# A change to a kernel

A Trainium2 kernel in raw Bass. Each change is traced through the code before it is run; then its result is given, and at the end why.

## The inputs

From the reference program:

~~~python
kernel_name = 'mk_adaln_attn_ffn_d1_seqx_r4_2ea6de'
~~~

The reference program's inputs, by name, type and shape:

~~~text
x: float32 [8, 256, 1024]
itok_B_0_23: int32 [8]
itok_B_3_7: int32 [8]
L0_cond_W: float32 [1024, 1024]
L0_cond_b: float32 [1024]
L0_cond_lora_As: float32 [32, 1024, 16]
L0_cond_lora_Bs: float32 [32, 16, 1024]
L0_attn_w_q: float32 [1024, 1024]
L0_attn_w_k: float32 [1024, 256]
L0_attn_w_v: float32 [1024, 256]
L0_attn_w_o: float32 [1024, 1024]
L0_cond2_weight: float32 [8, 1024, 1024]
L0_ffn_router_w: float32 [4, 1024]
L0_ffn_A: float32 [4, 16, 1024]
L0_ffn_B: float32 [4, 1024, 16]
~~~

## The kernel

This version passes the check below. Parts that the changes do not touch are left out, as marked.

~~~python
from contextlib import ExitStack
import numpy as np
import concourse.bass as bass
from concourse import mybir
P = 128
B, T, D = 8, 256, 1024
KT = D // P
H, G, HD = 32, 8, 32
HG = H // G
NKV = G * HD
NQKV = D + 2 * NKV
R = 16
LORA_SCALE = 2.0
E = 4
ER = E * R
EC = ER + E
FFN_SCALE = 4.0
T2 = 2 * T
PAIRS = B // 2
ATT_SCALE = float(HD) ** -0.5
F32 = mybir.dt.float32
F32R = mybir.dt.float32r
I32 = mybir.dt.int32
# ... lines 24 to 51 stand in the diff
    w_raw = at("w_raw", [P, KT, D], F32, R1)
# ... lines 53 to 62 stand in the diff
    w_landed = [sem(f"w_landed{k}") for k in range(KT)]
    q_landed = [sem(f"q_landed{k}") for k in range(KT)]
# ... lines 65 to 69 left out
    tile_hi, tile_lo = sem("tile_hi"), sem("tile_lo")
    bp_hi_done, bp_done, bp_stored = sem("bp_hi_done"), sem("bp_done"), sem("bp_stored")
# ... lines 72 to 74 left out
    st.b_used, st.bias_done, st.bp_stored, st.brow_stored = b_used, bias_done, bp_stored, brow_stored
    st.tile_lo, st.bp_done, st.brow_done, st.ones_set = tile_lo, bp_done, brow_done, ones_set
    def by_batch(ap):
        return ap.rearrange("p k b r -> p b k r")
    def bank(j, m):
        return (m + 2 * j) % 8
    def sync(sp, ahead):
# ... lines 82 to 92 left out
        for j in range(CHUNKS):
# ... lines 94 to 98 left out
            else:
                ahead(sp)
# ... lines 101 to 107 stand in the diff
        pool.memset(ones[:], 1.0).then_inc(ones_set, 1)
        pool.wait_ge(idx_landed, 32)
        for b in range(B):
            slot = pool.value_load(idx_sb[0:1, b:b + 1], min_val=0, max_val=31)
            pool.dma_start(bt_raw[:, b], lora_BT[bass.ds(slot, 1)].rearrange("s p k r -> p (s k) r")
                           ).then_inc(bt_landed, 16)
    def scalar(act, ahead):
# ... lines 115 to 117 left out
        for k in range(KT):
            split_q(0, k)
            act.wait_ge(w_landed[k], 16)
            nc.scalar.activation(w_hi[:, k], w_raw[:, k], ACT.Copy).then_inc(w_hi_done, 1)
        act.wait_ge(bt_landed, 16 * B)
        nc.scalar.activation(by_batch(bt_hi[:]), bt_raw[:], ACT.Copy).then_inc(bt_hi_done, 1)
# ... lines 124 to 143 stand in the diff
        def split_q(j, k):
            dve.wait_ge(q_hi_done, KT * j + k + 1)
            dve.tensor_tensor(q_lo[:, k], q_raw[:, k], f(q_hi[:, k]), ALU.subtract).then_inc(q_lo_done, 1)
# ... lines 147 to 166 left out
        dve.tensor_tensor(by_batch(bt_lo[:]), bt_raw[:], by_batch(f(bt_hi[:])), ALU.subtract).then_inc(bt_lo_done, 1)
        dve.wait_ge(id_landed, 16)
        for j in range(CHUNKS):
            accumulate(j)
            if j == CHUNKS - 1:
# ... lines 172 to 187 stand in the diff
    def tensor(pe):
        def first_row_tile():
            for i, (w, q) in enumerate(((w_hi, q_hi), (w_hi, q_lo), (w_lo, q_hi))):
# ... lines 191 to 199 left out
        for j in range(CHUNKS):
# ... lines 201 to 225 left out
            for k in range(KT):
                for i, (b, q) in enumerate(((bt_hi, q_hi), (bt_hi, q_lo), (bt_lo, q_hi))):
                    mm = pe.matmul(psF[:, bank(j, 0)], b[:, k].rearrange("p b r -> p (b r)"), q[:, k],
# ... lines 229 to 232 left out
            pe.wait_ge(tile_lo, KT * j + 2)
            pe.wait_ge(acc_done, 2 * KT * (j + 1))
            pe.matmul(psF[0:2, bank(j, 1)], ones[:, 0:2], acc[:], start=True, stop=True).then_inc(bias_done, 1)
# ... lines 236 to 262 stand in the diff
    for w in WORK[n % STEPS][part] if n < N else []:
        p = n // STEPS + (w[0] == "+")
        u, _, ks = w.lstrip("+").partition(":")
        first, end = (int(v) for v in ks.split("-")) if ks else (0, KT)
        if p < PAIRS:
# ... lines 268 to 283 stand in the diff
    QS = 3
    st = Stage()
# ... lines 286 to 300 stand in the diff
    psP = ctx.enter_context(nc.psum_tensor("psP", [P, 2, 512], F32))
    psS = ctx.enter_context(nc.psum_tensor("psS", [P, 2, 512], F32))
    psT = ctx.enter_context(nc.psum_tensor("psT", [P, 2, 512], F32))
    psO = ctx.enter_context(nc.psum_tensor("psO", [P, 2, T], F32))
    psM = ctx.enter_context(nc.psum_tensor("psM", [P, 512], F32))
    x_landed = [sem(f"x_landed{k}") for k in range(KT)]
# ... lines 307 to 313 stand in the diff
    q_dup = [sem(f"q_dup{j}") for j in range(QS)]
    s_done, s_max = sem("s_done"), sem("s_max")
# ... lines 316 to 319 left out
    sum_done, pv_done, o_copied = sem("sum_done"), sem("pv_done"), sem("o_copied")
    den_landed, rden_done, rden_stored = sem("den_landed"), sem("rden_done"), sem("rden_stored")
    o_stored = [sem(f"o_stored{i}") for i in range(2)]
    st.proj_done, st.proj_act, st.proj_dve, st.s_max = proj_done, proj_act, proj_dve, s_max
    st.exp_done, st.pv_done, st.o_copied, st.o_stored = exp_done, pv_done, o_copied, o_stored
# ... lines 325 to 327 left out
    def where(n):
        s = n % STEPS
# ... lines 330 to 335 stand in the diff
        for i in range(2):
            sp.wait_ge(o_stored[i], 32 * G * (p + 1))
# ... lines 338 to 354 left out
    def split_x_hi(act, p, k):
        act.wait_ge(x_landed[k], 16 * (p + 1))
        nc.scalar.activation(x[:, k, 0], x_raw[:, k, 1], ACT.Copy).then_inc(x_hi_done, 1)
    def split_x_lo(dve, p, k):
        dve.wait_ge(x_hi_done, KT * p + k + 1)
# ... lines 360 to 375 stand in the diff
            load_x(sp, 0, k)
# ... lines 377 to 385 left out
            split_a_lo(dve, 0)
# ... lines 387 to 400 stand in the diff
            elif u[0] == "k":
                sp.dma_start(f(k_stack[32:64, :, 4 * j:4 * j + 4]),
                             f(k_stack[0:32, :, 4 * j:4 * j + 4])).then_inc(k_dup[j], 16)
        def step(n):
# ... lines 405 to 409 left out
            if 1 <= n <= N:
                _, _, c, slot = where(n - 1)
                sp.wait_ge(rows_done, n)
                for part in range(2):
                    sp.dma_start(f(q_stack[96 + part:97 + part, slot, c].rearrange("p h t -> p (h t)")),
                                 nmax_rows[8 * part:8 * part + 8, (n - 1) % 2]).then_inc(rows_landed[(n - 1) % 2], 16)
# ... lines 416 to 422 stand in the diff
                sp.wait_ge(o_copied, n - 2)
                o, b = o_sb[(n - 3) % 2], 2 * po + co
                sp.dma_start(oT[b, :, go], o[:, 0]).then_inc(o_stored[(n - 3) % 2], 16)
                sp.dma_start(den_scratch[b, :, go], o[0:P:HD, 1]).then_inc(o_stored[(n - 3) % 2], 16)
            if p and n < N and s == 5:
# ... lines 428 to 434 stand in the diff
            ahead.sync(sp, n)
        sp.wait_ge(before.bp_stored, 32 * CHUNKS)
        sp.wait_ge(before.brow_stored, 16 * CHUNKS)
# ... lines 438 to 442 left out
    def gpsimd(pool):
        def load_a(p):
            for c in range(2):
                slot = pool.value_load(idx_sb[0:1, 2 * p + c:2 * p + c + 1], min_val=0, max_val=31)
                pool.dma_start(a_raw[:, c], lora_A[bass.ds(slot, 1)].rearrange("s p k r -> p (s k) r")
# ... lines 448 to 454 stand in the diff
        pool.wait_ge(before.bias_done, CHUNKS)
        pool.memset(f(k_stack[96:98]), 1.0).then_inc(filled, 1)
# ... lines 457 to 463 stand in the diff
                if n and hp == 0:
                    pool.wait_ge(pv_done, n)
                heads = slice(hp * T2, (hp + 1) * T2)
# ... lines 467 to 479 stand in the diff
                ins = nc.scalar.activation(to(h), both(psP[32 * h:32 * h + 32, bank(p, u)]), ACT.Copy)
                if h == 1:
                    ins.then_inc(half_hi, 1)
            ins.then_inc(proj_act, 1)
# ... lines 484 to 487 left out
        def copy_q(p, g):
            slot, read_by = (G * p + g) % QS, 2 * (G * p + g - QS) + 1
            if read_by >= 0:
                act.wait_ge(st_done, TILES * (read_by + 1))
            copy_heads(p, f"q{g}", lambda h: q_stack[0:32, slot, :, h])
# ... lines 493 to 506 stand in the diff
            if i == 0 and n:
                act.wait_ge(pv_done, n)
            nc.scalar.activation(probs[:, i % 2, (i // 2) * 512:(i // 2 + 1) * 512], psT[:, i % 2],
                                 ACT.Exp, scale=ATT_SCALE).then_inc(exp_done, 1)
# ... lines 511 to 515 left out
        def step(n):
            p, s = n // STEPS, n % STEPS
            more = n < N and p + 1 < PAIRS
            if 1 <= n <= N:
                act.wait_ge(turned, n)
                nc.scalar.activation(nmax_rows[:, (n - 1) % 2], psM[0:16, 0:P], ACT.Copy).then_inc(rows_done, 1)
            if 2 <= n <= N + 1:
                exp(n - 2, 0)
# ... lines 524 to 533 stand in the diff
                exp(n - 2, 3)
# ... lines 535 to 548 stand in the diff
    def vector(dve):
# ... lines 550 to 568 stand in the diff
                slot = (G * p + j) % QS
                lows(p, u, lambda h: q_stack[32:64, slot, :, h], lambda h: q_stack[0:32, slot, :, h])
        def maxima(n, i):
            hp, qt = i // 2, i % 2
            dve.wait_ge(s_done, TILES * n + i + 1)
            dve.tensor_reduce(nmax[:, n % 2, 2 * hp:2 * hp + 2, qt], psS[:, i % 2].rearrange("p (h k) -> p h k", h=2),
                              AX.X, ALU.max, negate=True).then_inc(s_max, 1)
        def split_maxima(n):
# ... lines 577 to 580 left out
            dve.tensor_tensor(nmax_parts[:, n % 2, 8:16], flat, f(nmax_parts[:, n % 2, 0:8]),
                              ALU.subtract).then_inc(nmax_lo, 1)
        def step(n):
            p, s = n // STEPS, n % STEPS
            more = n < N and p + 1 < PAIRS
            if n < N:
# ... lines 587 to 596 stand in the diff
                maxima(n, 2)
                maxima(n, 3)
                split_maxima(n)
            if p and n < N and s == 6:
# ... lines 601 to 614 stand in the diff
    def tensor(pe):
# ... lines 616 to 646 stand in the diff
            i = BLOCKS.index(u)
            out = psP[:, bank(p, u)]
            for k in range(first, end):
                for n_, (w, part) in enumerate(((0, 0), (0, 1), (1, 0))):
                    mm = pe.matmul(out, wq[:, i, w, k * P:(k + 1) * P], x[:, k, part],
                                   start=(k == 0 and n_ == 0), stop=False)
                if u == "q7":
                    mm.then_inc(x_used, 1)
            if end == KT:
# ... lines 656 to 686 stand in the diff
            if n or i >= 2:
                pe.wait_ge(s_max, TILES * n + i - 1)
            for j in range(2):
                mm = pe.matmul(psS[:, i % 2, j * T:(j + 1) * T], q_stack[0:96, slot, c, 2 * hp + j, qt * P:(qt + 1) * P],
                               k_stack[0:96, c, g], start=True, stop=True)
            mm.then_inc(s_done, 1)
        def scores_t(n, i):
            p, g, c, slot = where(n)
            hp, kt = i // 2, i % 2
# ... lines 696 to 702 left out
        def outputs(n):
            p, g, c, _ = where(n)
            pe.wait_ge(exp_done, TILES * (n + 1))
# ... lines 706 to 715 stand in the diff
                mm = pe.matmul(psO[HD * h:HD * h + HD, 1], ones[:], p_sum[:, h * T:(h + 1) * T], start=True, stop=True)
            mm.then_inc(pv_done, 1)
# ... lines 718 to 722 left out
        def step(n):
# ... lines 724 to 737 left out
            run_work(n, 1)
# ... lines 739 to 748 stand in the diff
    st.sync, st.gpsimd, st.scalar, st.vector, st.tensor = sync, gpsimd, scalar, vector, tensor
    st.load_den, st.invert, st.store_rden = load_den, invert, store_rden
    return st
def finish_stage(nc, sem, at, ctx, wq, id_sb, idx_sb, before, ahead, xT, oT, rden_scratch, Wo, cond2, RA, ffn_B, outT):
    RAW, SPLIT = 4, 2
    ROWS_AT = [[0], [1], [2], [3], [4], [5], [6, 7], []]
    YT = KT // 2
    CH = 11
# ... lines 757 to 773 stand in the diff
    fb_stack = at("fb_stack", [P, D], F32R, R2 + 40960)
    g_t = at("g_t", [P, KT, EC], F32, R2 + 45056)
    mid = at("mid", [P, 2, EC], F32, R2 + 47232)
    shift, gate, losses = (at(name, [P, 2, E], F32, R2 + 51040 + 32 * i) for i, name in enumerate(("shift", "gate", "losses")))
# ... lines 778 to 784 left out
    psY = ctx.enter_context(nc.psum_tensor("psY", [P, 2, 512], F32))
    psX = ctx.enter_context(nc.psum_tensor("psX", [P, 2, 512], F32))
# ... lines 787 to 793 left out
    cond_hi_done, cond_lo_done, cond_used = sem("cond_hi_done"), sem("cond_lo_done"), sem("cond_used")
# ... lines 795 to 802 left out
    gated_hi_done, gated_lo_done = sem("gated_hi_done"), sem("gated_lo_done")
# ... lines 804 to 814 stand in the diff
        sp.wait_ge(before.rden_stored, 16 * (n // 2 + 1))
        for h in range(HG):
            sp.dma_start(rden_land(n % 2)[HD * h:HD * h + HD], rden_scratch[n, h:h + 1].to_broadcast([HD, G, T])
                         ).then_inc(o_landed[n % 2], 16)
        sp.dma_start(o_land(n % 2), oT[n]).then_inc(o_landed[n % 2], 16)
    def load_x(sp, n):
        sp.dma_start(x_sb[:, n % 2], xT[n]).then_inc(x_landed[n % 2], 16)
    def ahead_sync(sp, n):
        s = n - LAST
        for k in WO_LOAD.get(s, ()):
# ... lines 825 to 831 stand in the diff
        if s == 11:
            sp.wait_ge(before.x_used, KT * (PAIRS - 1) + 4)
# ... lines 834 to 840 left out
    def sync(sp):
# ... lines 842 to 860 left out
        store(B - 1)
        sp.wait_ge(stored, 16 * YT * B)
    def load_cond(pool, n, ks):
        slot = pool.value_load(idx_sb[0:1, n:n + 1], min_val=0, max_val=7)
# ... lines 865 to 871 stand in the diff
            load_cond(pool, n, range(RAW, KT) if n == 0 else range(KT))
# ... lines 873 to 882 left out
    def residual(dve, n, m):
# ... lines 884 to 887 left out
        dve.tensor_tensor(x_sb[:, c, m], x_sb[:, c, m], psW[:, m % 2, 0:T], ALU.add).then_inc(x2_done, 1)
    def w_o_tile(pe, n, m, ks):
        out = psW[:, m % 2, 0:T]
        if ks[0] == 0:
# ... lines 892 to 899 stand in the diff
            for i, (w, o) in enumerate(((0, 0), (0, 1), (1, 0))):
                mm = pe.matmul(out, wq[:, k, w, m * P:(m + 1) * P], o_part(n % 2, o)[:, k],
                               start=(k == 0 and i == 0), stop=(k == KT - 1 and i == 2))
        if ks[-1] == KT - 1:
            mm.then_inc(wo_done, 1)
    def cond_row_hi(act, r):
# ... lines 906 to 915 stand in the diff
        pe.wait_ge(cond_lo_done, r + 1)
        if k == 0:
            if n == 0:
                pe.wait_ge(ra_lo_done, 1)
# ... lines 920 to 926 stand in the diff
                               start=(k == 0 and i == 0), stop=(k == KT - 1 and i == 2))
        mm.then_inc(cond_used, 1)
# ... lines 929 to 1167 left out
    ahead.sync, ahead.gpsimd, ahead.scalar, ahead.vector = ahead_sync, ahead_gpsimd, ahead_scalar, ahead_vector
    ahead.tensor = ahead_tensor
# ... lines 1170 to 1172 left out
def build(nc, a, outT):
# ... lines 1174 to 1176 left out
    b_scratch = nc.dram_tensor("b_scratch", (2, P, NQKV), F32).ap()
    bb_scratch = nc.dram_tensor("bb_scratch", (2, NQKV), F32).ap()
    with ExitStack() as outer:
        def sem(name):
# ... lines 1181 to 1186 stand in the diff
        nmax = at("nmax", [P, 2, HG, 2], F32, SMALL + 736)
# ... lines 1188 to 1197 stand in the diff
                                  a["RA"], a["ffn_B"], outT)
# ... lines 1199 to 1234 left out
        "xT": tiles(np.swapaxes(x, 1, 2)),
# ... lines 1236 to 1239 left out
        "lora_A": tiles(np.asarray(L0_cond_lora_As)),
        "lora_BT": tiles(np.swapaxes(np.asarray(L0_cond_lora_Bs), 1, 2)),
# ... lines 1242 to 1259 left out
~~~

## The check

Each version is built for the chip and then run in the instruction-level simulator with its race detector on. The run must end, and the outputs must be finite and agree with the reference within bounds. A version can fail by a data race, a semaphore race, a deadlock, NaN or inf, wrong values, a read of memory that it has not written, or a refusal by the build. The simulator fills memory that was never written with NaN and refuses most reads of bytes that still belong to an earlier tile. The race detector takes semaphore waits and drains, with what follows from them, as order. Queue order serves between TensorE's matmuls and transposes, except in the row-tile case below; on another engine it does not order a compute instruction's write after an earlier compute instruction's read, whatever the distance. It also counts as data races, when nothing orders them, two engines on one PSUM bank and 32-partition quadrant, reads included; two matmuls from different row tiles of one tiling mode into one bank and quadrant; and two Pool instructions in which different Q7 cores both read or both write the same 16 partitions, the cores being counted from each operand's start partition. A wait on an engine's compute instruction covers its earlier compute instructions. Most reads of SBUF or PSUM bytes last written under another tensor's name are refused, padding included.

## Change 1, to the kernel above

~~~diff
--- before.py
+++ after.py
@@ -24,28 +24,33 @@
 ACT = mybir.ActivationFunctionType
 ALU = mybir.AluOpType
 AX = mybir.AxisListType
-BLOCKS = ["k0", "q0", "q1", "q2", "v0", "v1", "q3", "k1", "q4", "q5", "q6", "q7"]
+BLOCKS = ["k0", "q0", "q1", "q2", "q3", "k1", "q4", "q5", "q6", "q7", "v0", "v1"]
 NB = len(BLOCKS)
 CHUNKS = 3
 CB = NB // CHUNKS
+VB = BLOCKS.index("v0")
+VC = NKV + 4 * R
+V0 = 2 * R
 def columns(block):
     kind, j = block[0], int(block[1])
     return {"q": 0, "k": D, "v": D + NKV}[kind] + j * P
 def f(ap):
     return ap.bitcast(F32)
 BASE = 16512
-WQ = BASE
-SMALL = WQ + NB * 2 * D * 4
-R0 = SMALL + 1024
+SMALL = BASE
+WQ = SMALL + 1024
+VW = WQ + VB * 2 * D * 4
+E0 = WQ + NB * 2 * D * 4
+R0 = E0 + KT * 4 * R * 4
 R1 = R0 + 32768
-R2 = R1 + 22528
+R2 = R1 + 19968
 class Stage:
     pass
 def placer(nc):
     def at(name, shape, dt, offset):
         return nc.alloc_sbuf_tensor_at(name, shape, dt, offset=offset)
     return at
-def fold_stage(nc, sem, at, ctx, wq, id_sb, idx_sb, ones, W, Wqkv, bias, lora_BT, ident, idx, idx2_sb, idx2,
+def fold_stage(nc, sem, at, ctx, wq, v_hi, v_lo, id_sb, idx_sb, ones, W, Wqkv, bias, lora_BT, ident, idx, idx2_sb, idx2,
                b_scratch, bb_scratch):
     st = Stage()
     w_hi, w_lo = at("w_hi", [P, KT, D], F32R, R0), at("w_lo", [P, KT, D], F32R, R1)
@@ -53,10 +58,11 @@
     q_hi, q_lo = at("q_hi", [P, KT, 512], F32R, R1 + 32768), at("q_lo", [P, KT, 512], F32R, R1 + 49152)
     q_raw = at("q_raw", [P, KT, 512], F32, R1 + 49152)
     bt_hi, bt_lo = at("bt_hi", [P, KT, B, R], F32R, R1 + 65536), at("bt_lo", [P, KT, B, R], F32R, R1 + 69632)
-    bt_raw = at("bt_raw", [P, B, KT, R], F32, R1 + 73728)
-    bp = at("bp", [P, 2, 512], F32R, R1 + 73728)
-    acc = at("acc", [P, 512], F32, R1 + 77824)
-    brow = at("brow", [2, 512], F32R, R1 + 77824)
+    bt_raw = at("bt_raw", [P, B, KT, R], F32, WQ + 8 * 2 * D * 4)
+    bp_early, bp_last = at("bp_early", [P, 2, 512], F32R, WQ + 9 * 2 * D * 4), at("bp_last", [P, 2, 512], F32R, R1 + 61440)
+    bp = [bp_early, bp_early, bp_last]
+    acc = at("acc", [P, 512], F32, R1 + 73728)
+    brow = at("brow", [2, 512], F32R, R1 + 73728)
     bias_sb = at("bias_sb", [P, KT], F32, SMALL + 576)
     psF = ctx.enter_context(nc.psum_tensor("psF", [P, 8, 512], F32))
     idx_landed, id_landed, bias_landed = sem("idx_landed"), sem("id_landed"), sem("bias_landed")
@@ -101,7 +107,7 @@
             cols = slice(j * 512, (j + 1) * 512)
             sp.wait_ge(bp_done, j + 1)
             for part in range(2):
-                sp.dma_start(b_scratch[part, :, cols], f(bp[:, part])).then_inc(bp_stored, 16)
+                sp.dma_start(b_scratch[part, :, cols], f(bp[j][:, part])).then_inc(bp_stored, 16)
             sp.wait_ge(brow_done, j + 1)
             sp.dma_start(bb_scratch[:, cols], f(brow[:])).then_inc(brow_stored, 16)
     def gpsimd(pool):
@@ -124,20 +130,24 @@
         for j in range(CHUNKS):
             if j == CHUNKS - 1:
                 ahead(act, False)
+                act.wait_ge(bp_stored, 32 * j)
             for m in range(KT):
                 act.wait_ge(tile_done, KT * j + m + 1)
-                nc.scalar.activation(wq[:, CB * j:CB * (j + 1), 0, m * P:(m + 1) * P],
-                                     psF[:, bank(j, m)].rearrange("p (u c) -> p u c", u=CB),
-                                     ACT.Copy).then_inc(tile_hi, 1)
+                units = range(CB * j, CB * (j + 1))[:VB - CB * j]
+                ins = nc.scalar.activation(wq[:, units[0]:units[-1] + 1, 0, m * P:(m + 1) * P],
+                                           psF[:, bank(j, m), 0:P * len(units)].rearrange("p (u c) -> p u c", c=P), ACT.Copy)
+                if j == CHUNKS - 1:
+                    ins = nc.scalar.activation(v_hi[:, m, V0:V0 + NKV], psF[:, bank(j, m), P * len(units):512], ACT.Copy)
+                ins.then_inc(tile_hi, 1)
             if j + 1 < CHUNKS:
                 for k in range(KT):
                     split_q(j + 1, k)
             else:
                 ahead(act, True)
             act.wait_ge(b_used, KT * (j + 1))
-            if j:
-                act.wait_ge(bp_stored, 32 * j)
-            nc.scalar.activation(bp[:, 0], psF[:, bank(j, 0)], ACT.Copy).then_inc(bp_hi_done, 1)
+            if j == 1:
+                act.wait_ge(bp_stored, 32)
+            nc.scalar.activation(bp[j][:, 0], psF[:, bank(j, 0)], ACT.Copy).then_inc(bp_hi_done, 1)
             act.wait_ge(bias_done, j + 1)
             nc.scalar.activation(brow[:], psF[0:2, bank(j, 1)], ACT.Copy).then_inc(brow_hi_done, 1)
     def vector(dve, ahead):
@@ -172,16 +182,22 @@
                 ahead(dve, False)
             for m in range(KT):
                 dve.wait_ge(tile_hi, KT * j + m + 1)
-                units, cols = slice(CB * j, CB * (j + 1)), slice(m * P, (m + 1) * P)
-                dve.tensor_tensor(wq[:, units, 1, cols], psF[:, bank(j, m)].rearrange("p (u c) -> p u c", u=CB),
-                                  f(wq[:, units, 0, cols]), ALU.subtract).then_inc(tile_lo, 1)
+                units, cols = range(CB * j, CB * (j + 1))[:VB - CB * j], slice(m * P, (m + 1) * P)
+                u = slice(units[0], units[-1] + 1)
+                ins = dve.tensor_tensor(wq[:, u, 1, cols],
+                                        psF[:, bank(j, m), 0:P * len(units)].rearrange("p (u c) -> p u c", c=P),
+                                        f(wq[:, u, 0, cols]), ALU.subtract)
+                if j == CHUNKS - 1:
+                    ins = dve.tensor_tensor(v_lo[:, m], psF[:, bank(j, m), P * len(units):512],
+                                            f(v_hi[:, m, V0:V0 + NKV]), ALU.subtract)
+                ins.then_inc(tile_lo, 1)
             if j + 1 < CHUNKS:
                 for k in range(KT):
                     split_q(j + 1, k)
             else:
                 ahead(dve, True)
             dve.wait_ge(bp_hi_done, j + 1)
-            dve.tensor_tensor(bp[:, 1], psF[:, bank(j, 0)], f(bp[:, 0]), ALU.subtract).then_inc(bp_done, 1)
+            dve.tensor_tensor(bp[j][:, 1], psF[:, bank(j, 0)], f(bp[j][:, 0]), ALU.subtract).then_inc(bp_done, 1)
             dve.wait_ge(brow_hi_done, j + 1)
             dve.scalar_tensor_tensor(brow[:], f(brow[:]), id_sb[0:2, 1:2], psF[0:2, bank(j, 1)],
                                      ALU.mult, ALU.subtract).then_inc(brow_done, 1)
@@ -236,27 +252,28 @@
     st.sync, st.gpsimd, st.scalar, st.vector, st.tensor = sync, gpsimd, scalar, vector, tensor
     return st
 WORK = [
-    (["v0"], ["q2:0-4"]),
-    (["q2:4-6"], ["q2:6-8"]),
-    (["v1"], ["v2"]),
-    (["v3"], ["q3:0-4"]),
-    (["q3:4-8"], ["k1:0-4"]),
-    (["k1:4-8"], ["q4:0-3"]),
+    (["r0", "r1"], ["q2:0-3"]),
+    (["q2:3-6"], ["q2:6-8"]),
+    (["q3:0-2"], ["q3:2-5"]),
+    (["q3:5-8"], ["k1:0-2"]),
+    (["k1:2-4"], ["k1:4-6"]),
+    (["k1:6-8"], ["q4:0-3"]),
     (["q4:3-6"], ["q4:6-8"]),
     (["q5:0-3"], ["q5:3-5"]),
-    (["q5:5-8"], ["q6:0-3"]),
-    (["q6:3-6"], []),
-    (["q6:6-8"], ["q7:0-3"]),
-    (["q7:3-6"], []),
+    (["q5:5-8"], ["q6:0-2"]),
+    (["q6:2-4"], ["q6:4-6"]),
+    (["q6:6-8"], ["q7:0-2"]),
+    (["q7:2-4"], ["q7:4-6"]),
     (["q7:6-8"], []),
-    (["+u:0-4"], ["+u:4-8"]),
-    (["+k0"], ["+q0"]),
-    (["+q1:0-4"], ["+q1:4-8"]),
+    (["+v0:0-4", "+v1:0-4"], ["+v0:4-8", "+v1:4-8"]),
+    (["+v2", "+v3"], ["+t", "+k0"]),
+    (["+q0"], ["+q1"]),
 ]
-SEQ = ["u", "k0", "q0", "q1", "v0", "q2", "v1", "v2", "v3", "q3", "k1", "q4", "q5", "q6", "q7"]
+SEQ = ["v0", "v1", "v2", "v3", "t", "k0", "q0", "q1", "r0", "r1", "q2", "q3", "k1", "q4", "q5", "q6", "q7"]
 NS = len(SEQ)
-SEQ_DVE = [u for u in SEQ if u[0] != "v"]
-ND = len(SEQ_DVE)
+SEQ_ACT = [u for u in SEQ if u[0] != "r"]
+NA = len(SEQ_ACT)
+SEQ_QK = [u for u in SEQ if u[0] in "qk"]
 STEPS = 2 * G
 N = PAIRS * STEPS
 def work(n, part):
@@ -268,16 +285,11 @@
             yield p, u, first, end
 def finished(n, part):
     return [(p, u) for p, u, _, end in work(n, part) if end == KT]
-def evacuated(n, part):
-    if part:
-        return finished(n, 1)
-    late = [(p, u) for p, u in finished(n - 1, 0) if u == "v0"] if n else []
-    return late + [(p, u) for p, u in finished(n, 0) if u != "v0"]
 def unit(p, u):
     return NS * p + SEQ.index(u)
-def dve_unit(p, u):
-    return ND * p + SEQ_DVE.index(u)
-def attend_stage(nc, sem, at, ctx, wq, id_sb, idx_sb, ones, nmax, nmax_parts, before, ahead, xT, lora_A, b_scratch,
+def act_unit(p, u):
+    return NA * p + SEQ_ACT.index(u)
+def attend_stage(nc, sem, at, ctx, wq, v_hi, v_lo, id_sb, idx_sb, ones, nmax, nmax_parts, before, ahead, xT, lora_A, b_scratch,
                  bb_scratch, oT, den_scratch, rden_scratch):
     KK = 2
     TILES = 4
@@ -286,15 +298,14 @@
     x = at("x_hl", [P, KT, 2, T2], F32R, R0)
     x_raw = at("x_raw", [P, KT, 2, T2], F32, R0)
     p_sum = at("p_sum", [P, HG * T], F32, R1)
-    a_stack = at("a_stack", [P, 2, KT, 4 * R], F32R, R1 + 8192)
-    u_t = at("u_t", [32, T2], F32, R1 + 12288)
-    a_raw = at("a_raw", [P, 2, KT, R], F32, R1 + 12288)
-    u_stack = at("u_stack", [98, T2], F32R, R1 + 14336)
-    b_stack = at("b_stack", [98, NQKV], F32R, R1 + 16384)
+    u_stack = at("u_stack", [98, T2], F32R, R1 + 10240)
+    b_stack = at("b_stack", [98, NQKV], F32R, R1 + 12288)
+    a_raw = at("a_raw", [P, 2, KT, R], F32, R1 + 18432)
+    u_tok = at("u_tok", [P, TILES, 2, R], F32, R1 + 19456)
     k_stack = at("k_stack", [98, 2, G, T], F32R, R2)
     q_stack = at("q_stack", [98, QS, 2, HG, T], F32R, R2 + 16384)
     probs = at("probs", [P, KK, HG * T], F32, R2 + 40960)
-    v_sb = at("v_sb", [P, 2, KK, G, HD], F32, R2 + 49152)
+    v_sb = [at("v_sb0", [P, 2, KK, G, HD], F32, R1 + 6144), at("v_sb1", [P, 2, KK, G, HD], F32, R2 + 49152)]
     nmax_rows = at("nmax_rows", [16, 2, P], F32, R2 + 53248)
     o_sb = [at("o_sb0", [P, 2, T], F32, R1 + 4096), at("o_sb1", [P, 2, T], F32, R2 + 54272)]
     den_sb, rden_sb = at("den_sb", [P, P], F32, R2 + 56320), at("rden_sb", [P, P], F32, R2 + 56832)
@@ -307,7 +318,6 @@
     x_hi_done, x_lo_done, x_used = sem("x_hi_done"), sem("x_lo_done"), sem("x_used")
     a_landed, a_hi_done, a_lo_done = sem("a_landed"), sem("a_hi_done"), sem("a_lo_done")
     filled, b_landed = sem("filled"), sem("b_landed")
-    u_hi_done, u_dup_done, u_lo_done = sem("u_hi_done"), sem("u_dup_done"), sem("u_lo_done")
     proj_done, proj_act, proj_dve = sem("proj_done"), sem("proj_act"), sem("proj_dve")
     half_hi = sem("half_hi")
     k_dup = [sem(f"k_dup{j}") for j in range(2)]
@@ -330,6 +340,9 @@
         return n // STEPS, s // 2, s % 2, (n // 2) % QS
     def bank(p, u):
         return unit(p, u) % 2
+    def factor(c, low):
+        i = (NKV + V0 + low * R) if c == 0 else (1 - low) * R
+        return slice(i, i + R)
     def pair_rows(scratch, p):
         return scratch[2 * p:2 * p + 2].rearrange("b h g t -> (b h g t)").rearrange("(p i) -> p i", i=P)
     def load_den(sp, p):
@@ -360,16 +373,15 @@
         dve.tensor_tensor(x[:, k, 1], x_raw[:, k, 1], f(x[:, k, 0]), ALU.subtract).then_inc(x_lo_done, 1)
     def split_a_hi(act, p):
         act.wait_ge(a_landed, 32 * (p + 1))
-        if p == 0:
-            act.wait_ge(filled, 1)
+        if p:
+            act.wait_ge(proj_done, unit(p - 1, "v3") + 1)
         for c in range(2):
-            ins = nc.scalar.activation(a_stack[:, c, :, c * R:(c + 1) * R], a_raw[:, c], ACT.Copy)
+            ins = nc.scalar.activation(v_hi[:, :, factor(c, 0)], a_raw[:, c], ACT.Copy)
         ins.then_inc(a_hi_done, 1)
     def split_a_lo(dve, p):
         dve.wait_ge(a_hi_done, p + 1)
         for c in range(2):
-            ins = dve.tensor_tensor(a_stack[:, c, :, (2 + c) * R:(3 + c) * R], a_raw[:, c],
-                                    f(a_stack[:, c, :, c * R:(c + 1) * R]), ALU.subtract)
+            ins = dve.tensor_tensor(v_hi[:, :, factor(c, 1)], a_raw[:, c], f(v_hi[:, :, factor(c, 0)]), ALU.subtract)
         ins.then_inc(a_lo_done, 1)
     def ahead_sync(sp):
         for k in range(KT):
@@ -387,14 +399,14 @@
     def sync(sp):
         def load_b(p):
             if p:
-                sp.wait_ge(proj_done, unit(p, "u"))
+                sp.wait_ge(proj_done, unit(p, "v0"))
             for part, row in ((0, 0), (1, 32), (0, 64)):
                 sp.dma_start(f(b_stack[row:row + 32]), b_scratch[part, 32 * p:32 * p + 32]).then_inc(b_landed, 16)
             sp.dma_start(f(b_stack[96:98]), bb_scratch).then_inc(b_landed, 16)
         def double(p, u):
             j = int(u[1:] or 0)
             if u[0] in "qk":
-                sp.wait_ge(proj_act, unit(p, u) + 1)
+                sp.wait_ge(proj_act, act_unit(p, u) + 1)
             if u[0] == "q":
                 slot = (G * p + j) % QS
                 sp.dma_start(f(q_stack[64:96, slot]), f(q_stack[0:32, slot])).then_inc(q_dup[slot], 16)
@@ -416,7 +428,7 @@
             if more and s == 11:
                 for k in range(3, 6):
                     load_x(sp, p + 1, k)
-            for unit_ in evacuated(n, 0):
+            for unit_ in finished(n, 0):
                 double(*unit_)
             if n >= 3:
                 po, go, co, _ = where(n - 3)
@@ -428,7 +440,7 @@
                 load_den(sp, p - 1)
             if p and n < N and s == 7:
                 store_rden(sp, p - 1)
-            for unit_ in evacuated(n, 1):
+            for unit_ in finished(n, 1):
                 double(*unit_)
             if more and s == 13:
                 load_b(p + 1)
@@ -448,7 +460,7 @@
                                ).then_inc(a_landed, 16)
         pool.wait_ge(before.w_used, 6)
         load_a(0)
-        pool.memset(f(a_stack[:]), 0.0).then_inc(filled, 1)
+        pool.memset(u_tok[:], 0.0).then_inc(filled, 1)
         pool.wait_ge(filled, 1)
         pool.memset(f(u_stack[96:98]), -1.0).then_inc(filled, 1)
         pool.wait_ge(filled, 2)
@@ -457,7 +469,7 @@
         for n in range(N):
             p, s = n // STEPS, n % STEPS
             if s == 1 and p + 1 < PAIRS:
-                pool.wait_ge(u_lo_done, p + 1)
+                pool.wait_ge(a_lo_done, p + 1)
                 load_a(p + 1)
             for hp in range(2):
                 pool.wait_ge(exp_done, TILES * n + 2 * hp + 2)
@@ -467,13 +479,10 @@
                 pool.tensor_tensor(p_sum[:, heads], probs[:, 0, heads], probs[:, 1, heads], ALU.add).then_inc(sum_done, 1)
             ahead.gpsimd(pool, n + 2)
     def scalar(act):
-        def copy_u(p):
-            act.wait_ge(proj_done, unit(p, "u") + 1)
-            nc.scalar.activation(u_t[:], psP[32:64, bank(p, "u")], ACT.Copy).then_inc(proj_act, 1)
-            act.wait_ge(proj_dve, dve_unit(p, "u") + 1)
-            nc.scalar.activation(u_stack[0:32], u_t[:], ACT.Copy, scale=LORA_SCALE).then_inc(u_hi_done, 1)
-            act.wait_ge(u_hi_done, p + 1)
-            nc.scalar.activation(u_stack[32:64], f(u_stack[0:32]), ACT.Copy).then_inc(u_dup_done, 1)
+        def copy_t(p):
+            act.wait_ge(proj_done, unit(p, "t") + 1)
+            nc.scalar.activation(u_stack[0:32], psP[0:32, bank(p, "t")], ACT.Copy, scale=LORA_SCALE)
+            nc.scalar.activation(u_stack[32:64], psP[0:32, bank(p, "t")], ACT.Copy, scale=LORA_SCALE).then_inc(proj_act, 1)
         def copy_heads(p, u, to):
             act.wait_ge(proj_done, unit(p, u) + 1)
             for h in range(HG):
@@ -493,14 +502,15 @@
         def copy_v(p, t):
             c = t // 2
             act.wait_ge(proj_done, unit(p, f"v{t}") + 1)
-            if p:
-                act.wait_ge(pv_done, STEPS * p + c - 1)
-            nc.scalar.activation(v_sb[:, c, t % 2], psP[:, bank(p, f"v{t}"), 0:NKV].rearrange("p (g d) -> p g d", g=G),
+            if p >= 2:
+                act.wait_ge(pv_done, STEPS * (p - 1))
+            nc.scalar.activation(v_sb[p % 2][:, c, t % 2],
+                                 psP[:, bank(p, f"v{t}"), c * V0:c * V0 + NKV].rearrange("p (g d) -> p g d", g=G),
                                  ACT.Copy).then_inc(proj_act, 1)
         def evacuate(p, u):
-            if u == "u":
-                copy_u(p)
-            else:
+            if u == "t":
+                copy_t(p)
+            elif u[0] != "r":
                 {"k": copy_k, "q": copy_q, "v": copy_v}[u[0]](p, int(u[1]))
         def exp(n, i):
             act.wait_ge(st_done, TILES * n + i + 1)
@@ -524,10 +534,10 @@
                 exp(n - 2, 1)
             if n >= 3:
                 copy_o(n - 3)
-            for unit_ in evacuated(n, 0):
+            for unit_ in finished(n, 0):
                 evacuate(*unit_)
-            for unit_ in evacuated(n, 1):
-                if unit_[1][0] == "v":
+            for unit_ in finished(n, 1):
+                if unit_[1][0] in "vt":
                     evacuate(*unit_)
             if 2 <= n <= N + 1:
                 exp(n - 2, 2)
@@ -535,14 +545,14 @@
             if more and s == 9:
                 split_a_hi(act, p + 1)
             if more:
-                for k in {11: range(0, 6), 12: range(6, KT)}.get(s, ()):
+                for k in {11: range(0, 3), 12: range(3, KT)}.get(s, ()):
                     split_x_hi(act, p + 1, k)
-            for unit_ in evacuated(n, 1):
-                if unit_[1][0] != "v":
+            for unit_ in finished(n, 1):
+                if unit_[1][0] not in "vt":
                     evacuate(*unit_)
             ahead.scalar(act, n)
         act.wait_ge(filled, 3)
-        for u in ("u", "k0", "q0", "q1"):
+        for u in ("v0", "v1", "v2", "v3", "t", "k0", "q0", "q1"):
             evacuate(0, u)
         for n in range(N + 3):
             step(n)
@@ -550,19 +560,29 @@
         def lows(p, u, to, hi):
             for h in range(HG):
                 if h == 0:
-                    dve.wait_ge(half_hi, 10 * p + [v for v in SEQ if v[0] in "qk"].index(u) + 1)
+                    dve.wait_ge(half_hi, len(SEQ_QK) * p + SEQ_QK.index(u) + 1)
                 if h == 2:
-                    dve.wait_ge(proj_act, unit(p, u) + 1)
+                    dve.wait_ge(proj_act, act_unit(p, u) + 1)
                 ins = dve.tensor_tensor(to(h), both(psP[32 * h:32 * h + 32, bank(p, u)]), f(hi(h)), ALU.subtract)
             ins.then_inc(proj_dve, 1)
         def evacuate(p, u):
             j = int(u[1:] or 0)
-            if u == "u":
-                dve.wait_ge(proj_act, unit(p, "u") + 1)
-                dve.tensor_tensor(u_t[:], psP[0:32, bank(p, "u")], u_t[:], ALU.add).then_inc(proj_dve, 1)
-                dve.wait_ge(u_hi_done, p + 1)
-                dve.scalar_tensor_tensor(u_stack[64:96], u_t[:], LORA_SCALE, f(u_stack[0:32]),
-                                         ALU.mult, ALU.subtract).then_inc(u_lo_done, 1)
+            if u[0] == "v":
+                c, rows = j // 2, NKV * (1 - j // 2)
+                dve.wait_ge(proj_act, act_unit(p, u) + 1)
+                if p and j == 0:
+                    dve.wait_ge(proj_done, unit(p - 1, "t") + 1)
+                dve.tensor_reduce(u_tok[:, j, c], psP[:, bank(p, u), rows:rows + 2 * R].rearrange("p (h r) -> p r h", h=2),
+                                  AX.X, ALU.add).then_inc(proj_dve, 1)
+            elif u == "t":
+                dve.wait_ge(proj_act, act_unit(p, "t") + 1)
+                dve.scalar_tensor_tensor(u_stack[64:96], psP[0:32, bank(p, u)], LORA_SCALE, f(u_stack[0:32]),
+                                         ALU.mult, ALU.subtract).then_inc(proj_dve, 1)
+            elif u[0] == "r":
+                values = v_sb[p % 2][:, j].rearrange("p k g d -> p (k g d)")
+                dve.wait_ge(proj_done, unit(p, u) + 1)
+                dve.wait_ge(proj_act, act_unit(p, f"v{2 * j + 1}") + 1)
+                dve.tensor_tensor(values, values, psP[:, bank(p, u)], ALU.add).then_inc(proj_dve, 1)
             elif u[0] == "k":
                 lows(p, u, lambda i: k_stack[64:96, :, 4 * j + i], lambda i: k_stack[0:32, :, 4 * j + i])
             elif u[0] == "q":
@@ -587,10 +607,13 @@
                 maxima(n, 0)
                 maxima(n, 1)
             if more:
-                for k in {12: range(0, 6), 13: range(6, KT)}.get(s, ()):
+                for k in {12: range(0, 3), 13: range(3, KT)}.get(s, ()):
                     split_x_lo(dve, p + 1, k)
-            for unit_ in evacuated(n - 1, 1) if n else [(0, "q1")]:
-                if unit_[1] != "u":
+            for unit_ in finished(n - 1, 1) if n else [(0, "q1")]:
+                if unit_[1][0] in "qk":
+                    evacuate(*unit_)
+            for unit_ in finished(n, 0):
+                if unit_[1][0] not in "qk":
                     evacuate(*unit_)
             ahead.vector(dve, n, 0)
             if n < N:
@@ -601,14 +624,15 @@
                 invert(dve, p - 1)
             if more and s == 9:
                 split_a_lo(dve, p + 1)
-            for unit_ in evacuated(n, 0):
-                evacuate(*unit_)
-            for unit_ in evacuated(n, 1):
-                if unit_[1] == "u":
+            for unit_ in finished(n, 0):
+                if unit_[1][0] in "qk":
+                    evacuate(*unit_)
+            for unit_ in finished(n, 1):
+                if unit_[1][0] not in "qk":
                     evacuate(*unit_)
             ahead.vector(dve, n, 1)
         dve.wait_ge(filled, 3)
-        for u in ("u", "k0", "q0"):
+        for u in ("v0", "v1", "v2", "v3", "t", "k0", "q0"):
             evacuate(0, u)
         for n in range(N + 3):
             step(n)
@@ -616,31 +640,23 @@
         def free(p, u):
             i = unit(p, u) - 2
             if i >= 0:
-                pe.wait_ge(proj_act, i + 1)
                 q, v = i // NS, SEQ[i % NS]
-                if v in SEQ_DVE:
-                    pe.wait_ge(proj_dve, dve_unit(q, v) + 1)
+                if v in SEQ_ACT:
+                    pe.wait_ge(proj_act, act_unit(q, v) + 1)
+                pe.wait_ge(proj_dve, i + 1)
             else:
                 pe.wait_ge(before.tile_lo, CHUNKS * KT)
-        def project_u(p, first, end):
-            if first == 0:
-                free(p, "u")
-                pe.wait_ge(a_lo_done, p + 1)
-            out = psP[0:64, bank(p, "u")]
-            for k in range(first, end):
-                pe.wait_ge(x_lo_done, KT * p + k + 1)
-                for c in range(2):
-                    cols = slice(c * T, (c + 1) * T)
-                    pe.matmul(out[:, cols], a_stack[:, c, k], x[:, k, 0, cols], start=(k == 0 and c == 0), stop=False,
-                              skip_group_check=True)
-                    mm = pe.matmul(out[0:32, cols], a_stack[:, c, k, 0:32], x[:, k, 1, cols], start=False,
-                                   stop=(k == KT - 1), skip_group_check=True)
-            if end == KT:
-                mm.then_inc(proj_done, 1)
+        def turn_rows(p):
+            free(p, "t")
+            pe.wait_ge(proj_dve, unit(p, "v3") + 1)
+            for t in range(TILES):
+                mm = pe.transpose(psP[0:32, bank(p, "t"), t * P:(t + 1) * P],
+                                  u_tok[:, t].rearrange("p c r -> p (c r)"), id_sb[:])
+            mm.then_inc(proj_done, 1)
         def low_rank_ready(p):
             pe.wait_ge(b_landed, 64 * (p + 1))
-            pe.wait_ge(u_dup_done, p + 1)
-            pe.wait_ge(u_lo_done, p + 1)
+            pe.wait_ge(proj_act, act_unit(p, "t") + 1)
+            pe.wait_ge(proj_dve, unit(p, "t") + 1)
         def project(p, u, first, end):
             if first == 0:
                 free(p, u)
@@ -656,31 +672,53 @@
                 if u == "k0":
                     low_rank_ready(p)
                 pe.matmul(out, b_stack[:, i * P:(i + 1) * P], u_stack[:], start=False, stop=True).then_inc(proj_done, 1)
-        def project_v(p, t):
-            free(p, f"v{t}")
-            i = BLOCKS.index("v0")
-            out, toks = psP[:, bank(p, f"v{t}"), 0:NKV], slice(t * P, (t + 1) * P)
-            for k in range(KT):
-                for n_, (w, part) in enumerate(((0, 0), (0, 1), (1, 0))):
-                    pe.matmul(out, x[:, k, part, toks], wq[:, i:i + 2, w, k * P:(k + 1) * P],
-                              start=(k == 0 and n_ == 0), stop=False)
-            pe.matmul(out, u_stack[:, toks], b_stack[:, i * P:(i + 2) * P], start=False, stop=True).then_inc(proj_done, 1)
+        def project_v(p, t, first, end):
+            c, toks = t // 2, slice(t * P, (t + 1) * P)
+            if first == 0:
+                free(p, f"v{t}")
+                if t == 0:
+                    pe.wait_ge(a_lo_done, p + 1)
+            out = psP[:, bank(p, f"v{t}")]
+            hi_rows, lo_rows, lo_out = ((slice(V0, VC), slice(V0, VC - R), slice(0, NKV + R)) if c == 0 else
+                                        (slice(0, VC - V0), slice(R, VC - V0), slice(R, NKV + V0)))
+            for k in range(first, end):
+                if t == 0:
+                    pe.wait_ge(x_lo_done, KT * p + k + 1)
+                pe.matmul(out[:, 0:NKV + V0], x[:, k, 0, toks], v_hi[:, k, hi_rows], start=(k == 0), stop=False,
+                          skip_group_check=True)
+                pe.matmul(out[:, lo_out], x[:, k, 1, toks], v_hi[:, k, lo_rows], start=False, stop=False,
+                          skip_group_check=True)
+                mm = pe.matmul(out[:, c * V0:c * V0 + NKV], x[:, k, 0, toks], v_lo[:, k], start=False, stop=(k == KT - 1),
+                               skip_group_check=True)
+            if end == KT:
+                mm.then_inc(proj_done, 1)
+        def low_rank_v(p, c):
+            free(p, f"r{c}")
+            for t in range(2):
+                toks = slice(c * T + t * P, c * T + (t + 1) * P)
+                mm = pe.matmul(psP[:, bank(p, f"r{c}"), t * NKV:(t + 1) * NKV], u_stack[:, toks],
+                               b_stack[:, VB * P:(VB + 2) * P], start=True, stop=True)
+            mm.then_inc(proj_done, 1)
         def run_work(n, part):
             for p, u, first, end in work(n, part):
-                if u == "u":
-                    project_u(p, first, end)
-                elif u[0] == "v":
-                    project_v(p, int(u[1]))
-                else:
-                    project(p, u, first, end)
+                start_unit(p, u, first, end)
             ahead.tensor(pe, n, part)
+        def start_unit(p, u, first, end):
+            if u == "t":
+                turn_rows(p)
+            elif u[0] == "v":
+                project_v(p, int(u[1]), first, end)
+            elif u[0] == "r":
+                low_rank_v(p, int(u[1]))
+            else:
+                project(p, u, first, end)
         def scores(n, i):
             p, g, c, slot = where(n)
             hp, qt = i // 2, i % 2
             if i == 0:
                 if n == 0:
                     pe.wait_ge(filled, 3)
-                pe.wait_ge(proj_dve, dve_unit(p, f"q{g}") + 1)
+                pe.wait_ge(proj_dve, unit(p, f"q{g}") + 1)
                 pe.wait_ge(q_dup[slot], 16 * ((G * p + g) // QS + 1))
                 if g % 4 == 0:
                     pe.wait_ge(k_dup[g // 4], 16 * (p + 1))
@@ -706,10 +744,10 @@
             if n:
                 pe.wait_ge(o_copied, n)
             if g == 0:
-                pe.wait_ge(proj_act, unit(p, f"v{2 * c + 1}") + 1)
+                pe.wait_ge(proj_dve, unit(p, f"r{c}") + 1)
             for kt in range(KK):
                 for h in range(HG):
-                    pe.matmul(psO[HD * h:HD * h + HD, 0], v_sb[:, c, kt, g], probs[:, kt, h * T:(h + 1) * T],
+                    pe.matmul(psO[HD * h:HD * h + HD, 0], v_sb[p % 2][:, c, kt, g], probs[:, kt, h * T:(h + 1) * T],
                               start=(kt == 0), stop=(kt == KK - 1))
             pe.wait_ge(sum_done, 2 * (n + 1))
             for h in range(HG):
@@ -739,10 +777,8 @@
             if 2 <= n <= N + 1:
                 scores_t(n - 2, 2)
                 scores_t(n - 2, 3)
-        project_u(0, 0, KT)
-        project(0, "k0", 0, KT)
-        project(0, "q0", 0, KT)
-        project(0, "q1", 0, KT)
+        for u in ("v0", "v1", "v2", "v3", "t", "k0", "q0", "q1"):
+            start_unit(0, u, 0, KT)
         for n in range(N + 3):
             step(n)
     st.ahead_sync, st.ahead_scalar, st.ahead_vector = ahead_sync, ahead_scalar, ahead_vector
@@ -757,17 +793,19 @@
     LAST = N - STEPS
     ROWS_SPLIT = {15: [0, 1], 16: [2], 17: [3, 4], 18: [5]}
     ROWS_MULT = {(16, 1): 0, (17, 0): 1, (17, 1): 2, (18, 0): 3, (18, 1): 4}
-    WO_LOAD = {1: [0], 2: [1], 3: [2], 4: [3], 5: [4, 5], 6: [6], 7: [7]}
-    WO_FREE = ["q1", "q1", "q1", "q2", "v3", "v3", "q3", "k1"]
+    WO_LOAD = {1: [0], 2: [1], 3: [2], 4: [3], 5: [4], 6: [5], 7: [6], 8: [7]}
+    WO_FREE = ["q1", "q1", "q1", "q2", "q3", "k1", "q4", "q5"]
     WO_SPLIT = {3 + k: k for k in range(KT)}
     FIRST_TILES = {(12 + (m + 1) // 2, (m + 1) % 2): m for m in range(KT)}
     st = Stage()
     wo_raw = at("wo_raw", [P, KT, 2, D], F32, WQ)
     o_raw = at("o_raw", [P, 2, 2, KT, T], F32, WQ + KT * 2 * D * 4)
-    ra_raw = at("ra_raw", [P, KT, EC], F32, R0)
-    ra_hi, ra_lo = at("ra_hi", [P, KT, EC], F32R, R0 + 2176), at("ra_lo", [P, KT, EC], F32R, R0 + 4352)
+    ra_raw = at("ra_raw", [P, KT, EC], F32, R0 + 28672)
+    ra_hi, ra_lo = at("ra_hi", [P, KT, EC], F32R, E0 + 4096), at("ra_lo", [P, KT, EC], F32R, E0 + 6272)
     x_sb = at("x_sb", [P, 2, KT, T], F32, R0 + 8192)
-    cond_raw, cond_lo = at("cond_raw", [P, RAW, D], F32, R1 + 6144), at("cond_lo", [P, RAW, D], F32R, R1 + 6144)
+    cond_at = [R1 + 6144, R1 + 10240, R1 + 14336, E0]
+    cond_raw = [at(f"cond_raw{i}", [P, D], F32, offset) for i, offset in enumerate(cond_at)]
+    cond_lo = [at(f"cond_lo{i}", [P, D], F32R, offset) for i, offset in enumerate(cond_at)]
     cond_hi = at("cond_hi", [P, SPLIT, D], F32R, R0 + 24576)
     g_sb = at("g_sb", [EC, D], F32, R2 + 32768)
     fb_raw = at("fb_raw", [P, D], F32, R2 + 36864)
@@ -804,11 +842,11 @@
     y_done, y_added = sem("y_done"), sem("y_added")
     stored = sem("stored")
     def o_part(c, part):
-        return wq[:, 8 + 2 * c + part].rearrange("p w (k t) -> p (w k) t", t=T)
+        return wq[:, VB - 2 * c + part].rearrange("p w (k t) -> p (w k) t", t=T)
     def o_land(c):
-        return o_raw[:, c, 1]
+        return o_raw[:, 1 - c, 1]
     def rden_land(c):
-        return o_raw[:, c, 0]
+        return o_raw[:, 1 - c, 0]
     def load_o(sp, n):
         if n >= 2:
             sp.wait_ge(wo_done, KT * (n - 1))
@@ -825,7 +863,7 @@
             sp.wait_ge(before.proj_done, unit(PAIRS - 1, WO_FREE[k]) + 1)
             sp.dma_start(wo_raw[:, k, 1], Wo[k * P:(k + 1) * P]).then_inc(wo_landed[k], 16)
         if s == 8:
-            sp.wait_ge(before.proj_done, unit(PAIRS - 1, "q5") + 1)
+            sp.wait_ge(before.proj_done, unit(PAIRS - 1, "v3") + 1)
             for i in range(2):
                 sp.wait_ge(before.o_stored[i], 32 * G)
             load_o(sp, 0)
@@ -865,7 +903,7 @@
         for k in ks:
             if KT * n + k >= RAW:
                 pool.wait_ge(cond_used, KT * n + k - RAW + 1)
-            pool.dma_start(cond_raw[:, k % RAW], cond2[bass.ds(slot, 1), k].rearrange("s p d -> (s p) d")
+            pool.dma_start(cond_raw[k % RAW][:], cond2[bass.ds(slot, 1), k].rearrange("s p d -> (s p) d")
                            ).then_inc(cond_landed[k % RAW], 16)
     def gpsimd(pool):
         for n in range(B):
@@ -892,8 +930,8 @@
             if n == 0 and m < 2:
                 pe.wait_ge(wo_lo_done, KT)
                 pe.wait_ge(o_lo_done, 1)
-                pe.wait_ge(before.proj_act, PAIRS * NS - 1 + m)
-                pe.wait_ge(before.proj_dve, PAIRS * ND - 1 + m)
+                pe.wait_ge(before.proj_act, PAIRS * NA - 1 + m)
+                pe.wait_ge(before.proj_dve, PAIRS * NS - 1 + m)
             else:
                 pe.wait_ge(x2_done, KT * n + m - 1)
         for k in ks:
@@ -906,10 +944,10 @@
         act.wait_ge(cond_landed[r % RAW], 16 * (r // RAW + 1))
         if r >= SPLIT:
             act.wait_ge(cond_used, r - SPLIT + 1)
-        nc.scalar.activation(cond_hi[:, r % SPLIT], cond_raw[:, r % RAW], ACT.Copy).then_inc(cond_hi_done, 1)
+        nc.scalar.activation(cond_hi[:, r % SPLIT], cond_raw[r % RAW][:], ACT.Copy).then_inc(cond_hi_done, 1)
     def cond_row_lo(dve, r):
         dve.wait_ge(cond_hi_done, r + 1)
-        dve.tensor_tensor(cond_lo[:, r % RAW], cond_raw[:, r % RAW], f(cond_hi[:, r % SPLIT]),
+        dve.tensor_tensor(cond_lo[r % RAW][:], cond_raw[r % RAW][:], f(cond_hi[:, r % SPLIT]),
                           ALU.subtract).then_inc(cond_lo_done, 1)
     def cond_row(pe, n, k):
         r = KT * n + k
@@ -920,7 +958,7 @@
                 pe.wait_ge(before.s_max, 4 * N)
             else:
                 pe.wait_ge(g_copied, n)
-        for i, (a, w) in enumerate(((ra_hi, cond_hi[:, r % SPLIT]), (ra_hi, cond_lo[:, r % RAW]),
+        for i, (a, w) in enumerate(((ra_hi, cond_hi[:, r % SPLIT]), (ra_hi, cond_lo[r % RAW]),
                                     (ra_lo, cond_hi[:, r % SPLIT]))):
             for half in range(2):
                 mm = pe.matmul(psG[0:EC, half], a[:, k], w[:, half * 512:(half + 1) * 512],
@@ -1181,6 +1219,7 @@
             return outer.enter_context(nc.semaphore(name))
         at = placer(nc)
         wq = at("wq", [P, NB, 2, D], F32R, WQ)
+        v_hi, v_lo = at("v_hi", [P, KT, VC], F32R, VW), at("v_lo", [P, KT, NKV], F32R, VW + KT * VC * 4)
         id_sb = at("id_sb", [P, P], F32, SMALL)
         idx_a, idx_c = at("idx_a", [1, B], I32, SMALL + 512), at("idx_c", [1, B], I32, SMALL + 544)
         ones = at("ones", [P, HD], F32, SMALL + 608)
@@ -1188,10 +1227,10 @@
         nmax_parts = at("nmax_parts", [P, 2, 2 * HG * 2], F32R, SMALL + 800)
         ahead = Stage()
         with ExitStack() as ctx:
-            fold = fold_stage(nc, sem, at, ctx, wq, id_sb, idx_a, ones, a["W"], a["Wqkv"], a["bias"], a["lora_BT"],
+            fold = fold_stage(nc, sem, at, ctx, wq, v_hi, v_lo, id_sb, idx_a, ones, a["W"], a["Wqkv"], a["bias"], a["lora_BT"],
                               a["ident"], a["itok_A"], idx_c, a["itok_C"], b_scratch, bb_scratch)
         with ExitStack() as ctx:
-            attend = attend_stage(nc, sem, at, ctx, wq, id_sb, idx_a, ones, nmax, nmax_parts, fold, ahead, a["xT"],
+            attend = attend_stage(nc, sem, at, ctx, wq, v_hi, v_lo, id_sb, idx_a, ones, nmax, nmax_parts, fold, ahead, a["xT"],
                                   a["lora_A"], b_scratch, bb_scratch, oT, den_scratch, rden_scratch)
         with ExitStack() as ctx:
             finish = finish_stage(nc, sem, at, ctx, wq, id_sb, idx_c, attend, ahead, a["xT"], oT, rden_scratch, a["Wo"], a["cond2"],
~~~

### Trace

1. Inventory, in diff order.
- Constants: BLOCKS reordered; VB=10, VC=320, V0=32; SMALL, WQ, R0, R1, R2 moved; VW, E0 new.
- Fold: `bt_raw`, `bp_early`, `bp_last`, `acc`, `brow` moved; `v_hi`/`v_lo` filled in chunk 2; `bp_stored` waits changed.
- WORK/SEQ: 17 units, `u` gone, `t`, `r0`, `r1` new; `act_unit` replaces `dve_unit`.
- Attend: `a_stack`, `u_t` gone; `u_tok` new; `v_sb` doubled; LoRA factors sit in `v_hi`.
- Engines: `copy_t`, `turn_rows`, `project_v`, `low_rank_v`; DVE evacuates v, t, r; x splits become 0-3 and 3-8.
- Finish: WO_LOAD/WO_FREE, `ra_*`, `cond_*`, `o_part`, final counts.

2. Addresses. WQ=17536 and wq takes 98304 bytes, so E0=115840. VW=17536+81920=99456; `v_hi` 10240 reaches 109696, `v_lo` 8192 reaches 117888=R0. R1=150656, R2=170624. The fold ends with `acc` at R1+75776=226432, below 229376. In attend: p_sum to R1+4096, o_sb0 to 6144, v_sb0 to 10240, u_stack to 12288, b_stack to 18432, a_raw to 19456, u_tok to 19968=R2. These abut without overlap.

3. Fold aliases. `range(CB*j, CB*(j+1))[:VB-CB*j]` gives 0-3, 4-7, then 8,9. Can chunk 2 overwrite `bp_early` (block 9) while it is being stored? `act.wait_ge(bp_stored, 32 * j)` requires 64, and chunk 2's stores come only after `bp_done` 3. Chunk 1 waits for 32. `bt_raw` (block 8) was read by ACT and DVE before chunk 0's `bt_lo` matmuls, so chunk 2's `tile_done` lies behind it.

4. `bp_last` covers q_lo k=6,7. ACT writes it after `b_used` 24, past every PE use of q_lo. DVE accumulation is a second possible reader; bank(j,0) holds tile 0 that DVE drains after `accumulate(j)`, so the b matmul must lie behind `tile_lo`. That wait is in omitted lines, but the shared bank already needed it. DVE's low half waits for `bp_hi_done`.

5. `v_hi` columns. factor(0,0)=288:304, factor(0,1)=304:320, factor(1,0)=16:32, factor(1,1)=0:16, v=32:288. All 320 are written under that name, by F32R outputs. For c=0, hi_rows is 32:320 into 0:288, and lo_rows 32:304 into 0:272. For c=1, 0:288 into 0:288 and 16:288 into 16:288. Widths match. `v_lo` goes to the v columns only. The first matmul, start at k=0, covers all 288 columns, so later ones accumulate.

6. Reduction: rows start at 256 for c=0 and 0 for c=1; both orders are two runs of 16, summed into `u_tok[:, j, c]`. The other factor half stays at the memset zero, and DVE waits `filled` 3. Transposes put c=0 in rows 0:16 and c=1 in 16:32, as b_stack expects. Reuse waits for the previous `t`. `id_sb` is covered since DVE waited `id_landed`. ACT writes hi twice, DVE the low part after ACT; both low-rank waits are present.

7. `r0/r1`: each writes two 256-column halves with start=True. The Trainium skill's PSUM page says such a flag clears bits and not data, so the first half survives. DVE adds 512 values to `v_sb[p % 2][:, j]`, laid out kt,g,d as 2*256, after `proj_act` for v1 or v3. PE `outputs` waits on `proj_dve` of r{c}.

8. Reuse over pairs. v_sb0 for p=2 waits `pv_done` 16; p=3 waits 32: exact. `split_a_hi` waits previous v3. u_stack is rewritten after `t` on PE, which follows q7. load_b waits for 17p units.

9. Semaphore order. DVE near the boundary: v0,v1 at step 13; v2,v3 then t at 14; k0,q0 at 15; q1,r0,r1 at 16. That is SEQ order. ACT gives v0,v1,v2,v3,t,k0,q0,q1. Banks alternate across pairs since the unit number is global. `free` keeps the two-unit distance.

10. Does r1 in part 0 of step 0 deadlock? It needs q1's DVE evacuation, which follows maxima(n,0) and maxima(n,1). Likewise v0 k=3 in step 13 needs x_lo after those maxima. Both finish if PE issues scores(n,0..1) before `run_work(n, 0)`; those lines are left out. No printed line makes a cycle. In step 14 part 1, k0 waits for DVE `t`, which precedes k0 in DVE's list; ACT handles `t` before exp(n-2,2), whose scores_t come after run_work(n,1).

11. q3 now finishes in step 3 part 0. ACT waits st_done 8, which needs scores_t(1,3) at the end of PE step 3. That needs exp(1,1), issued before this evacuation. No cycle. q4: st_done 16 is reached in step 5, evacuation in 6. q7: step 11 against 12. Pair 1's q3 repeats the step 3 pattern.

12. Finish. WO_FREE for blocks 4-7 is q3,k1,q4,q5: matches BLOCKS; q5 finishes in step 8 part 0. Image 0 lands in blocks 10,11, over `v_hi`/`v_lo`, after v3 of the last pair. Image 1 uses 8,9 = q6,q7, the same units as formerly. `o_part(c)` = 10-2c matches `o_raw[:, 1-c]`. Final counts 60 and 68 preserve bank parity.

13. cond slot 3 at E0..E0+4096 touches v_lo's tail and x k=0; ra_hi/ra_lo end at R0+6400, below x_sb. `ra_raw` at R0+28672 lies on x k=7 and on cond_hi slot 1. Is it loaded before q7 k=7, step 12? The printed wait in `s == 11` covers only k 0-3, but what it guards beyond x_sb[0] (k 2,3) is left out. DVE's read of ra_raw against cond_hi[:,1] in step 15 also has its issuing lines left out. Open, not shown faulty.

14. Weighing: the column arithmetic, counts and alias waits agree. The riskiest new access is ra_raw over x k=7, with its load unseen; next is the early r1, closed only by PE's score-first order. Among printed accesses, the riskiest is v_sb reuse, closed by `act.wait_ge(pv_done, STEPS * (p - 1))`. The forecast is a pass, with reserve for a race at ra_raw.

Verdict before the run: it passes the check (chance of passing: 69 in 100).

### Result

The version passed the check. It also gave the right result on a Trainium2 chip.

## Why change 1 passed

A near version failed with a data race:

~~~text
PsumBankConflict: PSUM bank conflict (core 0): DVE READ(psP) and the earlier Activation READ(psP) both use PSUM bank 0, partitions 0-31, and nothing orders them: the earlier instruction is Activation instruction #82 and engine DVE is only synchronized with Activation instructions through #81.
Prior Instruction I-2117 : ACT Activation wait:S[proj_done]>=1 out=[dt.float32@v_sb0_82_set:[[1024, 128], [1, 256]]] in=[dt.float32@psP_set:[[1024, 128], [1, 256]], 0, 1, 0] func=ActivationFunctionType.Copy  update:S[proj_act]++1
[cut]
~~~

From that version to this one:

~~~diff
--- before.py
+++ after.py
@@ -319,5 +319,4 @@
     a_landed, a_hi_done, a_lo_done = sem("a_landed"), sem("a_hi_done"), sem("a_lo_done")
     filled, b_landed = sem("filled"), sem("b_landed")
-    u_hi_done = sem("u_hi_done")
     proj_done, proj_act, proj_dve = sem("proj_done"), sem("proj_act"), sem("proj_dve")
     half_hi = sem("half_hi")
@@ -483,5 +482,5 @@
         def copy_t(p):
             act.wait_ge(proj_done, unit(p, "t") + 1)
-            nc.scalar.activation(u_stack[0:32], psP[0:32, bank(p, "t")], ACT.Copy, scale=LORA_SCALE).then_inc(u_hi_done, 1)
+            nc.scalar.activation(u_stack[0:32], psP[0:32, bank(p, "t")], ACT.Copy, scale=LORA_SCALE)
             nc.scalar.activation(u_stack[32:64], psP[0:32, bank(p, "t")], ACT.Copy, scale=LORA_SCALE).then_inc(proj_act, 1)
         def copy_heads(p, u, to):
@@ -571,5 +570,5 @@
             if u[0] == "v":
                 c, rows = j // 2, NKV * (1 - j // 2)
-                dve.wait_ge(proj_done, unit(p, u) + 1)
+                dve.wait_ge(proj_act, act_unit(p, u) + 1)
                 if p and j == 0:
                     dve.wait_ge(proj_done, unit(p - 1, "t") + 1)
@@ -577,5 +576,5 @@
                                   AX.X, ALU.add).then_inc(proj_dve, 1)
             elif u == "t":
-                dve.wait_ge(u_hi_done, p + 1)
+                dve.wait_ge(proj_act, act_unit(p, "t") + 1)
                 dve.scalar_tensor_tensor(u_stack[64:96], psP[0:32, bank(p, u)], LORA_SCALE, f(u_stack[0:32]),
                                          ALU.mult, ALU.subtract).then_inc(proj_dve, 1)
~~~

The place most likely to break is psP, where Activation and DVE now evacuate the same v unit. For v0, `copy_v` reads columns 0:256 and the new `tensor_reduce` reads 256:288, in bank 0. The columns are disjoint, but the PSUM skill page counts two engines on one bank and quadrant as a collision, reads included. `dve.wait_ge(proj_act, act_unit(p, u) + 1)` puts the reduction after the Copy. In the other direction, `free` waits on both `proj_act` and `proj_dve` before PE refills the bank, so the next Copy follows the DVE read.

The near version waited only for `dve.wait_ge(proj_done, unit(p, u) + 1)`, which says that PE has finished. Its message names the Copy into v_sb0 that waits for proj_done>=1, which is v0's, and a DVE read of psP, bank 0, partitions 0-31; DVE is synchronized only through Activation #81, one short of #82. The DVE instruction is not printed; likely it is v0's reduction.

The near version's `u_hi_done` left a like gap at `t`: it covered the first Copy, while the second still read the bank. No run names that pair. `act_unit(p, "t") + 1` covers both Copies. The bank-and-quadrant rule comes from the skill page and the message.

The trace in hindsight. The forecast was right. Steps 8, 9 and 12 checked buffer reuse, unit order and final counts, and their numbers recount correctly. Step 6 caught the ACT-before-DVE order for `t`, but gave it no PSUM reason. For v units only step 7 cites a `proj_act` wait, the one before the r addition; the v reduction's own wait, the line the near version lacked, was never examined, and step 14 called `v_sb` reuse the riskiest printed access. Steps 4, 10 and 13 rested partly on left-out lines. The pass settles in the simulator their doubts about the `bp_last` readers, the early r1 and `ra_raw` over x k=7.

To carry over. When a change lets a second engine evacuate part of a PSUM bank, check that it waits for the first engine's last access to that bank and quadrant, not only for the matmul, even if both only read and their columns are disjoint.
